# A change to a kernel

A Trainium2 kernel in raw Bass. Each change is traced through the code before it is run; then its result is given, and at the end why.

## The inputs

From the reference program:

~~~python
kernel_name = 'mk_adj_resnorm_d4_adj_r2_85d72c'
~~~

The reference program's inputs, by name, type and shape:

~~~text
x: float32 [8, 1024, 128]
adj: float32 [1024, 1024]
L0_gnn_g_w: float32 [257]
L0_gnn_g_b: float32 []
L0_gnn_weight: float32 [128, 128]
L0_gnn_bias: float32 [128]
L1_gnn_w: float32 [128, 128]
L1_gnn_a_src: float32 [128]
L1_gnn_a_dst: float32 [128]
L2_gnn_Theta1: float32 [640, 128]
L2_gnn_bias: float32 [128]
L3_gnn_weight_1: float32 [128, 128, 7]
~~~

## The kernel

This version passes the check below. Parts that the changes do not touch are left out, as marked.

~~~python
from contextlib import ExitStack
import concourse.bass as bass
from concourse import mybir
ALU = mybir.AluOpType
ACT = mybir.ActivationFunctionType
F32 = mybir.dt.float32
F32R = mybir.dt.float32r
BF16 = mybir.dt.bfloat16
P = 128
S = 2
EPS = 1e-5
SLOPE = 0.2
FAR = -1e30
def gnn_kernel(
    nc: bass.Bass,
    x: bass.AP,
    adj: bass.AP,
    g_w: bass.AP,
    g_b: bass.AP,
    w_rel: bass.AP,
    b_rel: bass.AP,
    w_att: bass.AP,
    a_src: bass.AP,
    a_dst: bass.AP,
    theta: bass.AP,
    b_cheb: bass.AP,
    w_conv: bass.AP,
    out: bass.AP,
):
    B, N, D = x.shape
    NB = N // P
    PAIRS = B // S
    K_CHEB = theta.shape[0] // D
    K_CONV = w_conv.shape[2]
    assert D == P and w_att.shape == (D, D) and K_CHEB == 5 and K_CONV == 7 and NB == 8
    x_v = x.rearrange("(q s) (ib p) d -> q s p ib d", s=S, p=P)
    out_v = out.rearrange("(q s) (ib p) d -> q s p ib d", s=S, p=P)
    adj_v = adj.rearrange("(nb p) w -> nb p w", p=P)
    adj_c = adj.rearrange("(nb p) (wb c) -> wb p nb c", p=P, c=P)
    early = nc.dram_tensor("after_relation", (B, N, D), F32, kind="Internal").ap()
    early_v = early.rearrange("(q s) (ib p) d -> q s p ib d", s=S, p=P)
    mid = nc.dram_tensor("after_attention", (B, N, D), F32, kind="Internal").ap()
    mid_v = mid.rearrange("(q s) (ib p) d -> q s p ib d", s=S, p=P)
    dst_row = nc.dram_tensor("dst_row", (S, N), F32, kind="Internal").ap()
    shift_row = nc.dram_tensor("shift_row", (S, 2, N), F32, kind="Internal").ap()
    def wait(eng, sem, value):
        if not isinstance(value, int) or value > 0:
            eng.wait_ge(sem, value)
    ctx = ExitStack()
    with ctx:
        def sb(name, shape, dt=F32, c=ctx):
            return c.enter_context(nc.sbuf_tensor(name, shape, dt))
        def psum(name, shape, c=ctx):
            return c.enter_context(nc.psum_tensor(name, shape, F32))
        def sem(name, c=ctx):
            return c.enter_context(nc.semaphore(name))
        at_hi = sb("at_hi", [P, NB, N], F32R)
        at_lo = sb("at_lo", [P, NB, N], F32R)
        ident = sb("ident", [P, P])
        eps_t = sb("eps_t", [P, S * NB])
        half_t = sb("half_t", [P, S * NB])
        xin = sb("xin", [P, NB, S, D])
        x_in = [sem(f"x_in{s}") for s in range(S)]
        mid_in = sem("mid_in")
        w_all = sb("w_all", [P, K_CONV * D])
        theta_in = sem("theta_in")
        with ExitStack() as c12:
            mask_n = sb("mask_n", [P, NB, N], BF16, c12)
            mask_t = sb("mask_t", [P, NB, N], BF16, c12)
            w0 = sb("w0", [P, D + 2], F32, c12)
            w1 = sb("w1", [P, D + 2], F32, c12)
            w_r = sb("w_r", [P, 1], F32, c12)
            gb = sb("gb", [P, 1], F32, c12)
            g_i = sb("g_i", [P, 1], F32, c12)
            bias0 = sb("bias0", [P, D], F32, c12)
            h_ext = sb("h_ext", [P, S, NB, D + 1], F32, c12)
            with ExitStack() as c:
                a_in = sb("a_in", [P, NB, N], F32, c)
                att_w_t = sb("att_w_t", [P, D], F32, c)
                a_sd = sb("a_sd", [P, 2], F32, c)
                tp = psum("tp", [P, 4, 512], c)
                tw = psum("tw", [P, 512], c)
                td = psum("td", [P, 512], c)
                adj_in = [sem(f"adj_in{n}", c) for n in range(NB)]
                w_in = sem("w_in", c)
                g_in = sem("g_in", c)
                att_in = sem("att_in", c)
                zeroed = sem("zeroed", c)
                made = sem("made", c)
                t_ready = sem("t_ready", c)
                hi_done = sem("hi_done", c)
                lo_done = sem("lo_done", c)
                wt_ready = sem("wt_ready", c)
                wt_done = sem("wt_done", c)
                wsd_ready = sem("wsd_ready", c)
                block = c.enter_context(nc.Block())
                @block.sync
                def _(sp):
                    for n in range(NB):
                        sp.dma_start(a_in[:, n, :], adj_v[n]).then_inc(adj_in[n], 16)
                    for s in range(S):
                        sp.dma_start(xin[:, :, s, :], x_v[0, s]).then_inc(x_in[s], 16)
                    sp.dma_start(w0[:, 0:D], w_rel).then_inc(w_in, 16)
                    col = g_w.rearrange("(n a) -> n a", a=1)
                    sp.dma_start(w0[:, D:D + 1], col[D:2 * D, :]).then_inc(w_in, 16)
                    sp.dma_start(w0[:, D + 1:D + 2], col[0:D, :]).then_inc(w_in, 16)
                    sp.dma_start(w_r[:], g_w[2 * D:2 * D + 1].partition_broadcast(P)).then_inc(w_in, 16)
                    sp.dma_start(gb[:], g_b.rearrange("(a b) -> a b", a=1)[0].partition_broadcast(P)).then_inc(w_in, 16)
                    sp.dma_start(bias0[:], b_rel.partition_broadcast(P)).then_inc(w_in, 16)
                    sp.dma_start(g_i[:], col[D:2 * D, :]).then_inc(w_in, 16)
                    sp.wait_ge(w_in, 16 * 7)
                @block.gpsimd
                def _(pool):
                    pool.memset(ident[:], 0.0).then_inc(zeroed, 1)
                    pool.wait_ge(zeroed, 1)
                    pool.affine_select(out=ident[:], in_=ident[:], compare_op=ALU.not_equal, fill=1.0,
                                       base=0, pattern=[[-1, P]], channel_multiplier=1).then_inc(made, 1)
                    pool.memset(eps_t[:], EPS)
                    pool.memset(half_t[:], -0.5)
                    pool.memset(h_ext[:, :, :, D:D + 1], 1.0)
                @block.tensor
                def _(pe):
                    pe.wait_ge(made, 1)
                    pe.wait_ge(att_in, 64)
                    nc.tensor.transpose(tw[:, 0:P], w1[:, 0:D], ident[:]).then_inc(wt_ready, 1)
                    for h in range(2):
                        for jb in range(NB):
                            u = h * NB + jb
                            if u >= 4:
                                pe.wait_ge(lo_done, u - 3)
                            for k in range(4):
                                ib = h * 4 + k
                                if jb == 0:
                                    pe.wait_ge(adj_in[ib], 16)
                                last = nc.tensor.transpose(tp[:, u % 4, k * P:(k + 1) * P],
                                                           a_in[:, ib, jb * P:(jb + 1) * P], ident[:])
                            last.then_inc(t_ready, 1)
                    pe.wait_ge(wt_done, 1)
                    nc.tensor.matmul(td[:, 0:2], att_w_t[:], a_sd[:], start=True, stop=True).then_inc(wsd_ready, 1)
                @block.scalar
                def _(act):
                    act.dma_start(w1[:, 0:D], w_att).then_inc(att_in, 16)
                    act.dma_start(a_sd[:, 0:1], a_src.rearrange("(n a) -> n a", a=1)).then_inc(att_in, 16)
                    act.dma_start(a_sd[:, 1:2], a_dst.rearrange("(n a) -> n a", a=1)).then_inc(att_in, 16)
                    act.dma_start(w1[:, D:D + 1], a_dst.rearrange("(n a) -> n a", a=1)).then_inc(att_in, 16)
                    act.wait_ge(wt_ready, 1)
                    nc.scalar.activation(att_w_t[:], tw[:, 0:P], ACT.Copy).then_inc(wt_done, 1)
                    for u in range(2 * NB):
                        h, jb = u // NB, u % NB
                        act.wait_ge(t_ready, u + 1)
                        nc.scalar.activation(at_hi[:, jb, h * 512:(h + 1) * 512], tp[:, u % 4, :],
                                             ACT.Copy).then_inc(hi_done, 1)
                    act.wait_ge(wsd_ready, 1)
                    nc.scalar.activation(w1[:, D:D + 2], td[:, 0:2], ACT.Copy)
                @block.vector
                def _(dve):
                    def mask(n):
                        dve.wait_ge(adj_in[n], 16)
                        nc.vector.tensor_scalar(mask_n[:, n, :], a_in[:, n, :], 0.0, FAR, ALU.is_le, ALU.mult)
                    for n in range(NB // 2):
                        mask(n)
                    for u in range(2 * NB):
                        h, jb = u // NB, u % NB
                        if h == 1 and jb % 2 == 0:
                            mask((NB + jb) // 2)
                        half = slice(h * 512, (h + 1) * 512)
                        dve.wait_ge(hi_done, u + 1)
                        nc.vector.tensor_tensor(at_lo[:, jb, half], tp[:, u % 4, :],
                                                at_hi[:, jb, half].bitcast(F32), ALU.subtract).then_inc(lo_done, 1)
            with ExitStack() as c:
                TILES = 4
                x0 = sb("x0", [P, NB, S, D], F32, c)
                x1 = sb("x1", [P, S, NB, D], F32, c)
                x_t = sb("x_t", [P, S, N], F32, c)
                v_f = sb("v_f", [P, NB, S, D], F32, c)
                v_hi = sb("v_hi", [P, NB, S, D], F32R, c)
                v_lo = sb("v_lo", [P, NB, S, D], F32R, c)
                s_j = sb("s_j", [P, NB, S, 1], F32, c)
                x_sum = sb("x_sum", [P, S, 2], F32, c)
                mix = sb("mix", [P, S, D], F32, c)
                row = sb("row", [P, S, D], F32, c)
                stats = sb("stats", [P, S, NB, 6], F32, c)
                stats1 = sb("stats1", [P, NB, 6], F32, c)
                means = sb("means", [P, NB], F32, c)
                apart = sb("apart", [P, NB], F32, c)
                apart2 = sb("apart2", [P, NB], F32, c)
                between = sb("between", [P, NB], F32, c)
                within = sb("within", [P, NB], F32, c)
                within_e = sb("within_e", [P, NB], F32, c)
                dev = sb("dev", [P, NB], F32, c)
                root_dev = sb("root_dev", [P, NB], F32, c)
                m_rs = sb("m_rs", [P, NB], F32, c)
                four = sb("four", [P, 4, NB], F32, c)
                rs0 = sb("rs0", [P, S, NB], F32, c)
                rs1 = sb("rs1", [P, NB], F32, c)
                nm0 = sb("nm0", [P, S, NB], F32, c)
                nm1 = sb("nm1", [P, NB], F32, c)
                e_sd = sb("e_sd", [P, S, NB, 2], F32, c)
                e_d2 = sb("e_d2", [P, S, NB], F32, c)
                e_d8 = sb("e_d8", [P, S, NB], F32, c)
                top = sb("top", [P, S, NB], F32, c)
                z_t = sb("z_t", [P, S, NB], F32, c)
                m_t = sb("m_t", [P, S, NB], F32, c)
                shift = sb("shift", [P, S, 2, NB], F32, c)
                dst_bc = sb("dst_bc", [P, N], F32, c)
                shift_bc = sb("shift_bc", [P, S, 2, N], F32, c)
                junk = sb("junk", [P, N], BF16, c)
                pt = sb("pt", [P, TILES, N], F32, c)
                r_den = sb("r_den", [P, NB], F32, c)
                RING = 5
                ring = psum("ring", [P, RING, 512], c)
                att = psum("att", [P, 3, 512], c)
                GROUPS = [(0, 3), (3, 3), (6, 2)]
                LAG = 4
                kinds = ["a"] * 4 + ["d"] * 6 + ["d"] + ["d"] * NB + ["a"] * 5 + ["a"] * 5
                U_T, U_V, U_S, U_Y, U_H = 0, 4, 10, 11, 19
                UNITS = len(kinds)
                SLOTS = UNITS + 1
                assert SLOTS % RING == 0
                REL = {k: kinds.count(k) for k in "ad"}
                order = [kinds[:u + 1].count(kinds[u]) for u in range(UNITS)]
                unit_ready = sem("unit_ready", c)
                freed = {"a": sem("freed_by_scalar", c), "d": sem("freed_by_vector", c)}
                v_hi_done = sem("v_hi_done", c)
                stats0_ready = sem("stats0_ready", c)
                nm0_ready = sem("nm0_ready", c)
                x1_ready = [sem(f"x1_ready{s}", c) for s in range(S)]
                saved = sem("saved", c)
                stored = [sem(f"stored{s}", c) for s in range(S)]
                x1_in = [sem(f"x1_in{s}", c) for s in range(S)]
                dst_out = sem("dst_out", c)
                dst_in = sem("dst_in", c)
                shift_ready = sem("shift_ready", c)
# ... lines 234 to 239 left out
                att_free = sem("att_free", c)
                stats1_ready = sem("stats1_ready", c)
                nm1_ready = sem("nm1_ready", c)
                x2_ready = [sem(f"x2_ready{s}", c) for s in range(S)]
                step = sem("step", c)
                pool_step = sem("pool_step", c)
                block = c.enter_context(nc.Block())
                def v_view(bank, n):
                    return ring[:, bank, 0:n * (D + 2)].rearrange("p (k c) -> p k c", c=D + 2)
                @block.sync
                def _(sp):
                    def dst_to_row(p, s):
                        sp.wait_ge(freed["a"], p * REL["a"] + order[U_H + 5 * s + 4])
                        sp.dma_start(dst_row[s].rearrange("(ib p) -> p ib", p=P), e_sd[:, s, :, 1],
                                     allow_slow_non_contiguous=True).then_inc(dst_out, 16)
                    def spread_dst(p, s):
                        sp.wait_ge(dst_out, p * (16 * S) + (16 * s + 16))
                        sp.dma_start(dst_bc[:], dst_row[s].partition_broadcast(P)).then_inc(dst_in, 16)
                    def shift_to_row(p, s):
                        sp.wait_ge(shift_ready, p * S + (s + 1))
                        for k in range(2):
                            sp.dma_start(shift_row[s, k].rearrange("(ib p) -> p ib", p=P), shift[:, s, k, :],
                                         allow_slow_non_contiguous=True).then_inc(shift_out, 16)
                    def spread_shift(p, s):
                        sp.wait_ge(shift_out, p * (32 * S) + (32 * s + 32))
                        for k in range(2):
                            sp.dma_start(shift_bc[:, s, k, :],
                                         shift_row[s, k].partition_broadcast(P)).then_inc(shift_in[s], 16)
                    def store(p, s):
                        sp.wait_ge(x2_ready[s], p + 1)
                        sp.dma_start(mid_v[p, s], x1[:, s, :, :]).then_inc(stored[s], 16)
                    def save(p):
                        for s in range(S):
                            sp.wait_ge(x1_ready[s], p * 2 + 2)
                            sp.dma_start(early_v[p, s], x0[:, :, s, :]).then_inc(saved, 16)
                        sp.wait_ge(saved, p * (16 * S) + 16 * S)
                    def residual(p, s):
                        wait(sp, stored[s], p * 16)
                        sp.dma_start(x1[:, s, :, :], early_v[p, s]).then_inc(x1_in[s], 16)
                    def reload(p):
                        sp.wait_ge(v_hi_done, (p - 1) * (2 * 3) + 1)
                        for s in range(S):
                            sp.dma_start(xin[:, :, s, :], x_v[p, s]).then_inc(x_in[s], 16)
                    def steady(p, more):
                        if more:
                            reload(p + 2)
                        shift_to_row(p, 1)
                        spread_shift(p, 1)
                        save(p + 1)
                        dst_to_row(p + 1, 0)
                        spread_dst(p + 1, 0)
                        store(p, 0)
                        residual(p + 1, 0)
                        dst_to_row(p + 1, 1)
                        shift_to_row(p + 1, 0)
                        spread_dst(p + 1, 1)
                        spread_shift(p + 1, 0)
                        store(p, 1)
                        residual(p + 1, 1)
                    reload(1)
                    save(0)
                    for s in range(S):
                        residual(0, s)
                    dst_to_row(0, 0)
                    spread_dst(0, 0)
                    dst_to_row(0, 1)
                    shift_to_row(0, 0)
                    spread_dst(0, 1)
                    spread_shift(0, 0)
                    with sp.Fori(0, PAIRS - 2) as p:
                        steady(p, True)
                    steady(PAIRS - 2, False)
                    shift_to_row(PAIRS - 1, 1)
                    spread_shift(PAIRS - 1, 1)
                    sp.dma_start(w_all[:, 0:K_CHEB * D].rearrange("p (k o) -> p k o", o=D),
                                 theta.rearrange("(k f) o -> f k o", f=D)).then_inc(theta_in, 16)
                    for s in range(S):
                        sp.dma_start(xin[:, :, s, :], mid_v[0, s]).then_inc(mid_in, 16)
                    for s in range(S):
                        store(PAIRS - 1, s)
                    for s in range(S):
                        sp.wait_ge(stored[s], 16 * PAIRS)
                @block.tensor
                def _(pe):
                    def bank(p, u):
                        before = u - RING
                        if before < 0:
                            before = before + SLOTS
                            p = p - 1
                        if before == UNITS:
                            before -= RING
                        if not (isinstance(p, int) and p < 0):
                            wait(pe, freed[kinds[before]], p * REL[kinds[before]] + order[before])
                        return u % RING
                    def transposes(p, u, s, src):
                        for half in range(2):
                            if src is x0:
                                pe.wait_ge(x1_ready[s], p * 2 + (half + 1))
                            b = bank(p, u + half)
                            for k in range(4):
                                last = nc.tensor.transpose(ring[:, b, k * P:(k + 1) * P],
                                                           src[:, half * 4 + k, s, :], ident[:])
                            last.then_inc(unit_ready, 1)
                    def project(p, u, u_t, s, w):
                        wait(pe, freed["a"], p * REL["a"] + order[u_t + 1])
                        for g, (b0, n) in enumerate(GROUPS):
                            b = bank(p, u + g)
                            for k in range(n):
                                last = nc.tensor.matmul(v_view(b, n)[:, k, :], x_t[:, s, (b0 + k) * P:(b0 + k + 1) * P],
                                                        w[:], start=True, stop=True)
                            last.then_inc(unit_ready, 1)
# ... lines 351 to 382 left out
                    def turn(p, s):
                        transposes(p, U_H + 5 * s, s, x0)
                    def heads(p, s):
                        project(p, U_H + 5 * s + 2, U_H + 5 * s, s, w1)
# ... lines 387 to 422 left out
                def _(act):
                    def copy_t(p, u, s, total=False):
                        for half in range(2):
                            act.wait_ge(unit_ready, p * UNITS + (u + half + 1))
                            nc.scalar.activation(x_t[:, s, half * 512:(half + 1) * 512], ring[:, (u + half) % RING, :],
                                                 ACT.Copy,
                                                 accum_out=x_sum[:, s, half:half + 1] if total else None
                                                 ).then_inc(freed["a"], 1)
                    def relation(p):
                        for s in range(S):
                            copy_t(p, U_T + 2 * s, s, total=True)
                        for s in range(S):
                            for g, (b0, n) in enumerate(GROUPS):
                                u = U_V + 3 * s + g
                                act.wait_ge(unit_ready, p * UNITS + (u + 1))
                                src = v_view(u % RING, n)[:, :, 0:D]
                                nc.scalar.activation(v_f[:, b0:b0 + n, s, :], src, ACT.Copy)
                                nc.scalar.activation(v_hi[:, b0:b0 + n, s, :], src, ACT.Copy,
                                                     scale=w_r[:, 0:1]).then_inc(v_hi_done, 1)
                    def heads(p, s):
                        u = U_H + 5 * s
                        for g, (b0, n) in enumerate(GROUPS):
                            act.wait_ge(unit_ready, p * UNITS + (u + 2 + g + 1))
                            src = v_view((u + 2 + g) % RING, n)
                            nc.scalar.activation(h_ext[:, s, b0:b0 + n, 0:D], src[:, :, 0:D], ACT.Copy)
                            nc.scalar.activation(e_sd[:, s, b0:b0 + n, :], src[:, :, D:D + 2],
                                                 ACT.Copy).then_inc(freed["a"], 1)
                    def norm0(p, s):
                        act.wait_ge(nm0_ready, p * S + (s + 1))
                        for ib in range(NB):
                            last = nc.scalar.activation(x0[:, ib, s, :], x0[:, ib, s, :], ACT.Identity,
                                                        bias=nm0[:, s, ib:ib + 1], scale=rs0[:, s, ib:ib + 1])
                            if ib % 4 == 3:
                                last.then_inc(x1_ready[s], 1)
                    def norm1(p, s):
                        act.wait_ge(nm1_ready, p * S + (s + 1))
                        for ib in range(NB):
                            last = nc.scalar.activation(x1[:, s, ib, :], x1[:, s, ib, :], ACT.Identity,
                                                        bias=nm1[:, ib:ib + 1], scale=rs1[:, ib:ib + 1])
                        last.then_inc(x2_ready[s], 1)
                    def expo(p, s, b0, b1):
                        for jb in range(b0, b1):
                            act.wait_ge(masked, p * (S * NB) + (s * NB + jb + 1))
                            nc.scalar.activation(pt[:, jb % TILES, :], pt[:, jb % TILES, :], ACT.Exp,
                                                 bias=e_d2[:, s, jb:jb + 1]).then_inc(exp_done, 1)
                    def steady(p, more):
                        expo(p, 0, 0, NB)
                        norm0(p + 1, 0)
                        copy_t(p + 1, U_H, 0)
                        expo(p, 1, 0, 1)
                        heads(p + 1, 0)
                        expo(p, 1, 1, 2)
                        norm0(p + 1, 1)
                        expo(p, 1, 2, 4)
                        norm1(p, 0)
                        copy_t(p + 1, U_H + 5, 1)
                        expo(p, 1, 4, NB)
                        heads(p + 1, 1)
                        if more:
                            relation(p + 2)
                        norm1(p, 1)
                    relation(0)
                    for s in range(S):
                        norm0(0, s)
                        copy_t(0, U_H + 5 * s, s)
                        heads(0, s)
                    relation(1)
                    with act.Fori(0, PAIRS - 2) as p:
                        steady(p, True)
                    steady(PAIRS - 2, False)
                    expo(PAIRS - 1, 0, 0, NB)
                    expo(PAIRS - 1, 1, 0, 4)
                    norm1(PAIRS - 1, 0)
                    expo(PAIRS - 1, 1, 4, NB)
                    norm1(PAIRS - 1, 1)
                @block.vector
                def _(dve):
                    count = [0]
                    def link(ins):
                        count[0] += 1
                        ins.then_inc(step, 1)
                        dve.wait_ge(step, count[0])
                    def restart():
                        dve.sem_clear(step)
                        count[0] = 0
                    def project(p):
                        for s in range(S):
                            for g, (b0, n) in enumerate(GROUPS):
                                u = U_V + 3 * s + g
                                src = v_view(u % RING, n)
                                dve.wait_ge(v_hi_done, p * (2 * 3) + (s * 3 + g + 1))
                                nc.vector.scalar_tensor_tensor(
                                    out=v_lo[:, b0:b0 + n, s, :], in0=src[:, :, 0:D], scalar=w_r[:, 0:1],
                                    in1=v_hi[:, b0:b0 + n, s, :].bitcast(F32), op0=ALU.mult, op1=ALU.subtract)
                                nc.vector.tensor_copy(s_j[:, b0:b0 + n, s, :], src[:, :, D + 1:D + 2]).then_inc(freed["d"], 1)
                    def sums(p):
                        dve.wait_ge(unit_ready, p * UNITS + (U_S + 1))
                        src = ring[:, U_S % RING, :].rearrange("p (k s d) -> p k s d", k=2, s=S)
                        for t in range(S):
                            nc.vector.scalar_tensor_tensor(out=mix[:, t, :], in0=src[:, 0, t, :], scalar=g_i[:, 0:1],
                                                           in1=ident[:], op0=ALU.mult, op1=ALU.add)
                        link(nc.vector.tensor_tensor(row[:], src[:, 1, :, :],
                                                     bias0[:].unsqueeze(1).broadcast_to([P, S, D]), ALU.add))
                        nc.vector.scalar_tensor_tensor(out=row[:], in0=src[:, 0, :, :], scalar=gb[:, 0:1],
                                                       in1=row[:], op0=ALU.mult, op1=ALU.add).then_inc(freed["d"], 1)
                        dve.wait_ge(freed["d"], p * REL["d"] + order[U_S])
                    def row_sum(p, ib):
                        u = U_Y + ib
                        if ib == 0:
                            wait(dve, saved, p * (16 * S))
                        dve.wait_ge(unit_ready, p * UNITS + (u + 1))
                        nc.vector.tensor_tensor(x0[:, ib, :, :], ring[:, u % RING, 0:S * D].rearrange("p (s d) -> p s d", s=S),
                                                row[:], ALU.add).then_inc(freed["d"], 1)
                    def row_stats(p, ib):
                        dve.wait_ge(freed["d"], p * REL["d"] + order[U_Y + ib])
                        for s in range(S):
                            last = nc.vector.bn_stats(stats[:, s, ib, :], x0[:, ib, s, :])
                        if ib == NB - 1:
                            last.then_inc(stats0_ready, 1)
                    def maximum(p, s, b0=0, b1=NB):
                        if b0 == 0:
                            dve.wait_ge(dst_in, p * (16 * S) + (16 * s + 16))
                            nc.vector.tensor_scalar(e_d2[:, s, :], e_sd[:, s, :, 1], SLOPE, None, ALU.mult)
                            nc.vector.tensor_scalar(e_d8[:, s, :], e_sd[:, s, :, 1], 1.0 - SLOPE, None, ALU.mult)
                        for ib in range(b0, b1):
                            link(nc.vector.tensor_tensor_reduce(junk[:], mask_n[:, ib, :], dst_bc[:], 1.0,
                                                                3 * FAR, ALU.add, ALU.max, top[:, s, ib:ib + 1]))
                        if b1 < NB:
                            return
                        src = e_sd[:, s, :, 0]
                        link(nc.vector.tensor_tensor(z_t[:, s, :], src, top[:, s, :], ALU.add))
                        link(nc.vector.scalar_tensor_tensor(out=m_t[:, s, :], in0=z_t[:, s, :], scalar=SLOPE,
                                                            in1=z_t[:, s, :], op0=ALU.mult, op1=ALU.max))
                        nc.vector.tensor_tensor(shift[:, s, 0, :], src, m_t[:, s, :], ALU.subtract)
                        nc.vector.scalar_tensor_tensor(out=shift[:, s, 1, :], in0=src, scalar=SLOPE, in1=m_t[:, s, :],
                                                       op0=ALU.mult, op1=ALU.subtract).then_inc(shift_ready, 1)
                    def leaky(p, s, jb):
                        if jb == 0:
                            dve.wait_ge(shift_in[s], p * 32 + 32)
                        dve.wait_ge(tile_free, p * (S * NB) + (s * NB + jb + 1))
                        nc.vector.scalar_tensor_tensor(out=pt[:, jb % TILES, :], in0=shift_bc[:, s, 0, :],
                                                       scalar=e_d8[:, s, jb:jb + 1], in1=shift_bc[:, s, 1, :],
                                                       op0=ALU.add, op1=ALU.max).then_inc(leaky_done, 1)
                    def mask(p, s, jb):
                        tile = pt[:, jb % TILES, :]
                        dve.wait_ge(leaky_done, p * (S * NB) + (s * NB + jb + 1))
                        nc.vector.tensor_tensor(tile, tile, mask_t[:, jb, :], ALU.add).then_inc(masked, 1)
                    def scores(p, s, b0, b1):
                        for jb in range(b0, b1 + 1):
                            if jb < b1:
                                leaky(p, s, jb)
                            if jb > b0:
                                mask(p, s, jb - 1)
                    def finish(p, s):
                        dve.wait_ge(tile_free, p * (S * NB) + (s * NB + NB + TILES))
                        dve.wait_ge(x1_in[s], p * 16 + 16)
                        for g, (b0, n) in enumerate(GROUPS):
                            src = att[:, g, 0:n * (D + 1)].rearrange("p (k c) -> p k c", c=D + 1)
                            last = nc.vector.reciprocal(r_den[:, b0:b0 + n], src[:, :, D])
                        link(last)
                        for g, (b0, n) in enumerate(GROUPS):
                            for k in range(n):
                                last = nc.vector.scalar_tensor_tensor(
                                    out=x1[:, s, b0 + k, :], in0=att[:, g, k * (D + 1):k * (D + 1) + D],
                                    scalar=r_den[:, b0 + k:b0 + k + 1], in1=x1[:, s, b0 + k, :], op0=ALU.mult, op1=ALU.add)
                        last.then_inc(att_free, 1)
                        dve.wait_ge(att_free, p * S + (s + 2))
                        for ib in range(NB):
                            last = nc.vector.bn_stats(stats1[:, ib, :], x1[:, s, ib, :])
                        last.then_inc(stats1_ready, 1)
                    project(0)
                    sums(0)
                    for ib in range(NB):
                        row_sum(0, ib)
                        row_stats(0, ib)
                    for jb in range(NB):
                        nc.vector.tensor_scalar(mask_t[:, jb, :], at_hi[:, jb, :].bitcast(F32), 0.0, FAR,
                                                ALU.is_le, ALU.mult)
                    maximum(0, 0)
                    project(1)
                    restart()
                    def steady(p, more):
                        scores(p, 0, 0, 2)
                        sums(p + 1)
                        maximum(p, 1)
                        for n in range(NB // 2):
                            leaky(p, 0, n + 2)
                            row_sum(p + 1, 2 * n)
                            mask(p, 0, n + 2)
                            row_stats(p + 1, 2 * n)
                            if n == NB // 2 - 1:
                                scores(p, 0, 6, 7)
                            row_sum(p + 1, 2 * n + 1)
                            row_stats(p + 1, 2 * n + 1)
                        scores(p, 0, 7, NB)
                        scores(p, 1, 0, 2)
                        finish(p, 0)
                        scores(p, 1, 2, NB)
                        maximum(p + 1, 0)
                        if more:
                            project(p + 2)
                        finish(p, 1)
                        restart()
                    with dve.Fori(0, PAIRS - 2) as p:
                        steady(p, True)
                    steady(PAIRS - 2, False)
                    scores(PAIRS - 1, 0, 0, 2)
                    maximum(PAIRS - 1, 1)
                    scores(PAIRS - 1, 0, 2, NB)
                    scores(PAIRS - 1, 1, 0, 2)
                    finish(PAIRS - 1, 0)
                    scores(PAIRS - 1, 1, 2, NB)
                    finish(PAIRS - 1, 1)
                @block.gpsimd
                def _(pool):
                    def link(ins):
                        ins.then_inc(pool_step, 1)
                        pool.wait_ge(pool_step, 1)
                        pool.sem_clear(pool_step)
                    def root(st, rs, nm, done):
                        tt = pool.tensor_tensor
                        tt(apart[:], st[:, :, 1], st[:, :, 4], ALU.subtract)
                        tt(within[:], st[:, :, 2], st[:, :, 5], ALU.add)
                        link(tt(means[:], st[:, :, 1], st[:, :, 4], ALU.add))
                        tt(within_e[:], within[:], four[:, 1, :], ALU.add)
                        link(tt(apart2[:], apart[:], apart[:], ALU.mult))
                        link(tt(between[:], apart2[:], four[:, 0, :], ALU.mult))
                        link(tt(dev[:], within_e[:], between[:], ALU.add))
                        link(tt(root_dev[:], dev[:], half_t[:, 0:NB], ALU.pow))
                        tt(rs, root_dev[:], four[:, 2, :], ALU.mult)
                        link(tt(m_rs[:], means[:], root_dev[:], ALU.mult))
                        tt(nm, m_rs[:], four[:, 3, :], ALU.mult).then_inc(done, 1)
                    def relation(p):
                        pool.wait_ge(stats0_ready, p + 1)
                        for s in range(S):
                            root(stats[:, s, :, :], rs0[:, s, :], nm0[:, s, :], nm0_ready)
                    def finish(p, s):
                        pool.wait_ge(stats1_ready, p * S + (s + 1))
                        root(stats1[:], rs1[:], nm1[:], nm1_ready)
                    for n, value in enumerate((D / 4, D * EPS, D ** 0.5, -D ** 0.5 / 2)):
                        last = pool.memset(four[:, n, :], value)
                    link(last)
                    relation(0)
                    with pool.Fori(0, PAIRS - 1) as p:
                        relation(p + 1)
                        for s in range(S):
                            finish(p, s)
                    for s in range(S):
                        finish(PAIRS - 1, s)
        with ExitStack() as c:
            a_hi = sb("a_hi", [P, NB, N], F32R, c)
            a_lo = sb("a_lo", [P, NB, N], F32R, c)
            STAGE = 3
            a_in = sb("a_part", [P, STAGE, NB, P], F32, c)
            xb = sb("xb", [P, NB, S, D], F32, c)
            x_t = sb("x_t3", [P, NB, S, D], F32, c)
            z_hi = sb("z_hi", [P, 2, NB, S, D], F32R, c)
            z_lo = sb("z_lo", [P, 2, NB, S, D], F32R, c)
            y_t = sb("y_t3", [P, S, D], F32, c)
            w2 = sb("w2", [P, 3, D], F32, c)
            w3 = sb("w3", [P, 4, D], F32, c)
            bias2 = sb("bias2", [P, S, D], F32, c)
            stats = sb("stats3", [P, 2, S, 6], F32, c)
            mv = sb("mv3", [P, 2, S, 2], F32, c)
            var_e = sb("var_e3", [P, 2, S], F32, c)
            rs = sb("rs3", [P, 2, S], F32, c)
            RING = 8
            ring = psum("ring3", [P, RING, 512], c)
            HOPS = (2, 3)
            kinds, base = [], []
            for hops in HOPS:
                base.append(len(kinds))
                kinds += ["a"] * (NB // 2) + ["d"] * (NB * (1 + hops))
            UNITS = len(kinds)
            assert UNITS % RING == 0
            REL = {k: kinds.count(k) for k in "ad"}
            order = [kinds[:u + 1].count(kinds[u]) for u in range(UNITS)]
            SPLITS = NB * sum(HOPS)
# ... lines 701 to 718 left out
            BLOCKS = len(HOPS) * NB
            @block.sync
            def _(sp):
                def load_x(q):
                    for s in range(S):
                        sp.dma_start(xin[:, :, s, :], mid_v[q, s]).then_inc(mid_in, 16)
                def store(q, b0=0, b1=NB):
                    sp.wait_ge(normed, q * BLOCKS + (BLOCKS - NB + b1))
                    for s in range(S):
                        sp.dma_start(out_v[q, s][:, b0:b1, :], xb[:, b0:b1, s, :]).then_inc(stored, 16)
                for s in range(S):
                    sp.dma_start(bias2[:, s, :], b_cheb.partition_broadcast(P)).then_inc(bias_in, 16)
                for n in range(NB):
                    if n >= STAGE:
                        sp.wait_ge(a_lo_done, n - STAGE + 1)
                    sp.dma_start(a_in[:, n % STAGE, :, :], adj_c[n]).then_inc(adj_in[n % STAGE], 16)
                with sp.Fori(0, PAIRS - 1) as q:
                    sp.wait_ge(copied, q + 1)
                    load_x(q + 1)
                    store(q)
                store(PAIRS - 1, 0, NB - 2)
                store(PAIRS - 1, NB - 2, NB)
                sp.wait_ge(stored, 16 * S * (PAIRS + 1))
            @block.tensor
            def _(pe):
                def bank(q, u):
                    before = u - RING
                    if before < 0:
                        before, q = before + UNITS, q - 1
                    if not (isinstance(q, int) and q < 0):
                        wait(pe, freed[kinds[before]], q * REL[kinds[before]] + order[before])
                    return u % RING
                def times_w(q, b, ib, w, start):
                    for s in range(S):
                        last = nc.tensor.matmul(ring[:, b, s * D:(s + 1) * D], x_t[:, ib, s, :], w,
                                                start=start, stop=(start or s == S - 1))
                    return last
                def layer(q, n, src, a_h, a_l, w):
                    u = base[n]
                    def transposes(t):
                        if n == 0 and t == 0:
                            pe.wait_ge(mid_in, q * (16 * S) + 16 * S)
                        if n == 1:
                            pe.wait_ge(normed, q * BLOCKS + (2 * t + 2))
                        b = bank(q, u + t)
                        for k in range(2):
                            for s in range(S):
                                last = nc.tensor.transpose(ring[:, b, (k * S + s) * P:(k * S + s + 1) * P],
                                                           src[:, 2 * t + k, s, :], ident[:])
                        last.then_inc(unit_ready, 1)
                    for t in range(NB // 2):
                        transposes(t)
                    u += NB // 2
                    if isinstance(q, int) and q == 0:
                        pe.wait_ge((w2_ready, w3_ready)[n], 1)
                    for ib in range(NB):
                        if ib % 2 == 0:
                            wait(pe, freed["a"], q * REL["a"] + order[base[n] + ib // 2])
                        b = bank(q, u + ib)
                        times_w(q, b, ib, w[:, 0, :], True).then_inc(unit_ready, 1)
                    for hop in range(HOPS[n]):
                        u += NB
                        for ib in range(NB):
                            if isinstance(q, int) and q == 0 and n == 0 and hop == 0:
                                pe.wait_ge(a_lo_done, ib + 1)
                            b = bank(q, u + ib)
                            for jb in range(NB):
                                if ib == 0:
                                    wait(pe, freed["d"], q * REL["d"] + order[u - NB + jb])
                                for k, (a, z) in enumerate(((a_h, z_hi), (a_h, z_lo), (a_l, z_hi))):
                                    nc.tensor.matmul(ring[:, b, 0:S * D], a[:, jb, ib * P:(ib + 1) * P],
                                                     z[:, hop % 2, jb, :, :].rearrange("p s d -> p (s d)"),
                                                     start=(jb == 0 and k == 0), stop=False)
                            times_w(q, b, ib, w[:, hop + 1, :], False).then_inc(unit_ready, 1)
                def pair(q):
                    layer(q, 0, xin, a_hi, a_lo, w2)
                    layer(q, 1, xb, at_hi, at_lo, w3)
                pair(0)
                with pe.Fori(1, PAIRS) as q:
                    pair(q)
            @block.scalar
            def _(act):
                def split_graph(i):
                    act.wait_ge(adj_in[i % STAGE], 16 * (i // STAGE + 1))
                    nc.scalar.activation(a_hi[:, :, i * P:(i + 1) * P], a_in[:, i % STAGE, :, :],
                                         ACT.Copy).then_inc(a_hi_done, 1)
                def layer(q, n):
                    u = base[n]
                    for t in range(NB // 2):
                        act.wait_ge(unit_ready, q * UNITS + (u + t + 1))
                        nc.scalar.activation(x_t[:, 2 * t:2 * t + 2, :, :].rearrange("p k s d -> p (k s d)"),
                                             ring[:, (u + t) % RING, :], ACT.Copy).then_inc(freed["a"], 1)
                    u += NB // 2
                    for k in range(HOPS[n]):
                        opening = isinstance(q, int) and q == 0 and n == 0 and k == 0
                        for ib in range(NB):
                            if opening and ib == NB // 2:
                                split_graph(0)
                            act.wait_ge(unit_ready, q * UNITS + (u + ib + 1))
                            nc.scalar.activation(z_hi[:, k % 2, ib, :, :].rearrange("p s d -> p (s d)"),
                                                 ring[:, (u + ib) % RING, 0:S * D], ACT.Copy).then_inc(split_hi, 1)
                        u += NB
                        if opening:
                            for i in range(1, NB):
                                split_graph(i)
                        if n == 0 and k == 0:
                            wait(act, stored, q * (16 * S))
                            nc.scalar.activation(xb[:], xin[:], ACT.Copy).then_inc(copied, 1)
                def pair(q):
                    layer(q, 0)
                    layer(q, 1)
                act.wait_ge(w2_ready, 1)
                act.dma_start(w_all[:], w_conv.rearrange("i o k -> i (o k)")).then_inc(conv_in, 16)
                pair(0)
                with act.Fori(1, PAIRS) as q:
                    pair(q)
            @block.vector
            def _(dve):
                count = [0]
                def link(ins):
                    count[0] += 1
                    ins.then_inc(step, 1)
                    dve.wait_ge(step, count[0])
                def weights():
                    dve.wait_ge(theta_in, 16)
                    th = w_all[:, 0:K_CHEB * D].rearrange("p (k o) -> p k o", o=D)
                    nc.vector.tensor_tensor(w2[:, 1, :], th[:, 1, :], th[:, 3, :], ALU.add)
                    link(nc.vector.tensor_tensor(w2[:, 0, :], th[:, 2, :], th[:, 4, :], ALU.add))
                    link(nc.vector.tensor_tensor(w2[:, 2, :], th[:, 0, :], w2[:, 0, :], ALU.subtract))
                    nc.vector.tensor_scalar(w2[:, 0, :], w2[:, 0, :], 2.0, None, ALU.mult).then_inc(w2_ready, 1)
                    dve.wait_ge(conv_in, 16)
                    cv = w_all[:].rearrange("p (o k) -> p k o", k=K_CONV)
                    nc.vector.tensor_copy(w3[:, 3, :], cv[:, 0, :])
                    for k in range(3):
                        last = nc.vector.tensor_tensor(w3[:, 2 - k, :], cv[:, 1 + k, :], cv[:, 4 + k, :], ALU.add)
                    last.then_inc(w3_ready, 1)
                def stats_of(ib):
                    for s in range(S):
                        last = nc.vector.bn_stats(stats[:, ib % 2, s, :], xb[:, ib, s, :])
                    link(last)
                    for s in range(S):
                        last = nc.vector.bn_aggr(mv[:, ib % 2, s, :], stats[:, ib % 2, s, :])
                    last.then_inc(mv_ready, 1)
                def norm(q, n, ib):
                    dve.wait_ge(rs_ready, q * BLOCKS + (n * NB + ib + 1))
                    for s in range(S):
                        last = nc.vector.tensor_scalar(xb[:, ib, s, :], xb[:, ib, s, :], mv[:, ib % 2, s, 0:1],
                                                       rs[:, ib % 2, s:s + 1], ALU.subtract, ALU.mult)
                    last.then_inc(normed, 1)
                def split_graph(i):
                    dve.wait_ge(a_hi_done, i + 1)
                    nc.vector.tensor_tensor(a_lo[:, :, i * P:(i + 1) * P], a_in[:, i % STAGE, :, :],
                                            a_hi[:, :, i * P:(i + 1) * P].bitcast(F32),
                                            ALU.subtract).then_inc(a_lo_done, 1)
                def layer(q, n):
# ... lines 874 to 889 left out
                    for ib in range(NB):
# ... lines 891 to 894 left out
                        if n == 0:
                            nc.vector.tensor_tensor(y_t[:], got, bias2[:], ALU.add).then_inc(freed["d"], 1)
                            dve.wait_ge(freed["d"], q * REL["d"] + order[u + ib])
                            link(nc.vector.scalar_tensor_tensor(out=xb[:, ib, :, :].rearrange("p s d -> p (s d)"),
                                                                in0=y_t[:].rearrange("p s d -> p (s d)"), scalar=0.0,
                                                                in1=xb[:, ib, :, :].rearrange("p s d -> p (s d)"),
                                                                op0=ALU.max, op1=ALU.add))
                        else:
                            nc.vector.tensor_tensor(xb[:, ib, :, :], got, xb[:, ib, :, :], ALU.add).then_inc(freed["d"], 1)
                            dve.wait_ge(freed["d"], q * REL["d"] + order[u + ib])
                        stats_of(ib)
# ... lines 906 to 908 left out
                def pair(q):
                    layer(q, 0)
                    layer(q, 1)
                    dve.sem_clear(step)
                    count[0] = 0
# ... lines 914 to 919 left out
            def _(pool):
                def roots(q):
                    for n in range(BLOCKS):
                        k = n % 2
                        pool.wait_ge(mv_ready, q * BLOCKS + (n + 1))
                        pool.tensor_tensor(var_e[:, k, :], mv[:, k, :, 1], eps_t[:, 0:S], ALU.add).then_inc(pool_step, 1)
                        pool.wait_ge(pool_step, 1)
                        pool.sem_clear(pool_step)
                        pool.tensor_tensor(rs[:, k, :], var_e[:, k, :], half_t[:, 0:S], ALU.pow).then_inc(rs_ready, 1)
                with pool.Fori(0, PAIRS) as q:
                    roots(q)
_INS = ['x', 'adj', 'L0_gnn_g_w', 'L0_gnn_g_b', 'L0_gnn_weight', 'L0_gnn_bias', 'L1_gnn_w', 'L1_gnn_a_src',
        'L1_gnn_a_dst', 'L2_gnn_Theta1', 'L2_gnn_bias', 'L3_gnn_weight_1']
_OUTS = [((8, 1024, 128), 'float32')]
def kernel(**inputs):
# ... lines 935 to 940 left out
    for name in _INS:
        a = _np.ascontiguousarray(inputs[name]).reshape(_np.shape(inputs[name]) or (1,))
        arrays[f"in_{name}_dram"] = a
        args.append(nc.dram_tensor(f"in_{name}_dram", a.shape, _mybir.dt.from_np(a.dtype), kind="ExternalInput").ap())
    for i, (shape, dtype) in enumerate(_OUTS):
        dt = _mybir.dt.from_np(_np.dtype(dtype))
        args.append(nc.dram_tensor(f"out_{i}_dram", shape, dt, kind="ExternalOutput").ap())
# ... lines 948 to 952 left out
~~~

## The check

Each version is built for the chip and then run in the instruction-level simulator with its race detector on. The run must end, and the outputs must be finite and agree with the reference within bounds. A version can fail by a data race, a semaphore race, a deadlock, NaN or inf, wrong values, a read of memory that it has not written, or a refusal by the build. The simulator fills memory that was never written with NaN and refuses most reads of bytes that still belong to an earlier tile.

## Change 1, to the kernel above

~~~diff
--- before.py
+++ after.py
@@ -297,11 +297,11 @@
                         store(p, 1)
                         residual(p + 1, 1)
                     reload(1)
-                    save(0)
-                    for s in range(S):
-                        residual(0, s)
                     dst_to_row(0, 0)
                     spread_dst(0, 0)
+                    save(0)
+                    for s in range(S):
+                        residual(0, s)
                     dst_to_row(0, 1)
                     shift_to_row(0, 0)
                     spread_dst(0, 1)
@@ -491,10 +491,9 @@
                         steady(p, True)
                     steady(PAIRS - 2, False)
                     expo(PAIRS - 1, 0, 0, NB)
-                    expo(PAIRS - 1, 1, 0, 4)
-                    norm1(PAIRS - 1, 0)
-                    expo(PAIRS - 1, 1, 4, NB)
-                    norm1(PAIRS - 1, 1)
+                    expo(PAIRS - 1, 1, 0, NB)
+                    for s in range(S):
+                        norm1(PAIRS - 1, s)
                 @block.vector
                 def _(dve):
                     count = [0]
~~~

### Trace

1. The hunks in order.
   - Hunk 1, SP prologue: `dst_to_row(0, 0)` and `spread_dst(0, 0)` move ahead of `save(0)` and the two `residual(0, s)`. It touches `e_sd`, `dst_row`, `dst_bc`, `x0`, `early`, `x1` and semaphores freed["a"], `dst_out`, `dst_in`, `x1_ready`, `saved`, `x1_in`.
   - Hunk 2, ACT tail: `expo(PAIRS - 1, 1, 0, 4)`, `norm1(.., 0)`, `expo(.., 4, NB)`, `norm1(.., 1)` becomes all eight exps of s=1, then both `norm1`. It touches `pt`, `e_d2`, `x1`, `nm1`, `rs1`, `nm1_ready`, `masked`, `exp_done`, `x2_ready`.

2. Hunk 1, can SP now block on something that `save(0)` used to release? `dst_to_row(0, 0)` waits freed["a"] for order[U_H + 4] = order[23] = 4 + 5 = 9. ACT gives 4 in `relation(0)`, 2 in `copy_t(0, 19, 0)` and 3 in `heads(0, 0)`, which is 9. Before that stands `norm0(0, 0)`, fed by pool `relation(0)` and DVE `row_stats`. The DVE gate `wait(dve, saved, p * (16 * S))` is 0 for p=0 and emits nothing. ACT reaches 9 without `saved`.

3. Hunk 1, were orders borrowed from the old position? `row_sum(1, 0)` overwrites `x0` only after `saved` >= 32, an explicit wait. `finish` waits `x1_in[s]` itself. `dst_out` holds exactly 16 when `spread_dst(0, 0)` waits for 16, since `dst_to_row(0, 1)` is still issued later. `dst_bc` is next written by `spread_dst(0, 1)`, behind `shift_to_row(0, 0)`, whose `shift_ready` >= 1 follows DVE's `maximum(0, 0)` reads. Those lines close hunk 1.

4. Hunk 2, do the exps still get their tiles? `expo(3, 1, 4, 8)` (B=8, PAIRS=4) waits `masked` up to 3*16 + 8 + 8 = 64. DVE produces these in `scores(3, 1, 2, NB)`, after `finish(3, 0)`. That `finish` waits `tile_free`, `x1_in`, `step` and `att_free`, none of which ACT's `norm1` increments. The interior of `attend` on PE is left out; no printed line ties it to `norm1`. No cycle appears.

5. Hunk 2, what kept the single `rs1` and `nm1` of s=0 alive? They are `[P, NB]`, with no s index. Pool `finish(3, 0)` writes them and raises `nm1_ready` to 7; `norm1(3, 0)` reads them as `bias=nm1[:, ib:ib + 1], scale=rs1[:, ib:ib + 1]`. Pool `finish(3, 1)` overwrites them after `pool.wait_ge(stats1_ready, 8)`. No pool wait names `x2_ready`.
   Before the change the order was indirect. The eighth increment of `stats1_ready` comes from DVE `finish(3, 1)`, which waits `tile_free` 3*16 + 8 + 8 + 4 = 68, that is, the last tile of s=1 consumed. That tile needs the exp of jb=7, issued on ACT after `norm1(3, 0)`. The Trainium skill's PSUM page says ScalarE's queue is strict FIFO, so that exp's completion stood behind the reads.

6. After the change, does any edge replace it? The exp of jb=7 is issued before `norm1(3, 0)`. Once it is done: PE consumes the tile, `tile_free` reaches 68, DVE `finish(3, 1)` runs, `stats1_ready` reaches 8, and pool `root` writes `rs1` and `nm1`. None of these steps follows ACT's eight activations of `norm1(3, 0)`. `finish`'s other waits are `x1_in[1]`, set by `residual(3, 1)` in `steady(2, False)`, and DVE's own `att_free` and `step`; none of these follows them. So pool's write and ACT's read are unordered.

7. Is `stats1` exposed too? DVE `finish(3, 1)` rewrites it by `bn_stats(stats1[:, ib, :], ...)`, while pool `finish(3, 0)` reads it in `root`. Formerly pool's read preceded `nm1_ready` 7, on which `norm1(3, 0)` waited, and then exps 4 to 7. Now ACT waits on `nm1_ready` only after the exps, so that chain is gone as well: a second write-after-read with no order.

8. Does the steady loop keep its chain? `steady` is untouched: `norm1(p, 0)` precedes `expo(p, 1, 4, NB)`, and `norm1(p, 1)` precedes the next `expo(p + 1, 0, ..)`. Only the last pair is hit. In `x1` the two batches use disjoint s, and `x2_ready[s]` still follows each `norm1`.

9. Weighing. Hunk 1 is a legal reordering. Hunk 2 removes the only printed order between s=0's use of `stats1`, `nm1`, `rs1` and their rewriting for s=1. The values may well come out right, because ACT's eight short activations probably finish before DVE and pool reach the rewrite, but the missing order exists on every schedule and the race detector is on. The forecast is a data race in the last pair, on `stats1` first or on `rs1`/`nm1`. The unseen lines of `attend` are the only remaining doubt.

Verdict before the run: it fails with a data race (chance of passing: 5 in 100).

### Result

The version failed with a data race.

~~~text
RaceCondition: Single-core race (core 0)
WRITE(stats1) without proper synchronization with prior op READ(stats1) which is Pool instruction #172, but this WRITE is only synchronized with Pool instructions through #169.
Prior Instruction I-2985 :  PL TensorTensor out=[dt.float32@means_set:[[8, 128], [1, 8]]] in=[dt.float32@stats1_set+1:[[48, 128], [6, 8]], dt.float32@stats1_set+4:[[48, 128], [6, 8]]] op=AluOpType.add  update:S[pool_step]++1
Current Instruction I-2809 : DVE BNStats wait:S[att_free]>=9 out=[dt.float32@stats1_set:[[48, 128], [1, 6]]] in=[dt.float32@x1_set+1024:[[2048, 128], [1, 128]]] 
~~~

## Trying a fix

Step 7 found it: `att_free` >= 9 marks DVE `finish(3, 1)`, whose `stats1` write knows Pool only through #169, not the `means` read #172. A repair needs DVE to await `nm1_ready` 7 and, for step 6's `rs1`/`nm1`, Pool to await `x2_ready[0]` 4.

~~~diff
--- before.py
+++ after.py
@@ -632,4 +632,5 @@
                     finish(PAIRS - 1, 0)
                     scores(PAIRS - 1, 1, 2, NB)
+                    dve.wait_ge(nm1_ready, PAIRS * S - 1)
                     finish(PAIRS - 1, 1)
                 @block.gpsimd
@@ -668,4 +669,6 @@
                             finish(p, s)
                     for s in range(S):
+                        if s > 0:
+                            pool.wait_ge(x2_ready[s - 1], PAIRS)
                         finish(PAIRS - 1, s)
         with ExitStack() as c:
~~~

`nm1_ready` 7 follows Pool's reads of `stats1`, and `x2_ready[0]` 4 follows ACT's reads of `rs1` and `nm1`, so both rewrites are ordered. The new risk is a deadlock: ACT's `norm1(3, 0)` needs only the s=1 exps and `nm1_ready` 7, and neither needs the delayed finishes. Eight stays the last count of `nm1_ready`, and it comes after 7. A left-out line remains the doubt. Chance of passing: 93 in 100.

The patched version passed the check.

The pass confirms that the last pair's missing order is restored without touching hunk 1 or the merged exps; nothing was run on a chip. It cures the fault. The Pool wait was never tested alone, and no message named `rs1` or `nm1`. The DVE wait stands earlier than it must: DVE's reciprocals and `x1` sums of s=1 now wait too, where only `bn_stats` had to. The two waits are also not the only repair: by the printed code, one DVE wait for `x2_ready[0]` 4 before that `bn_stats` would follow both Pool's reads of `stats1` and ACT's reads of `rs1` and `nm1`; it was not run.

## Why change 1 failed

A rewrite needs an order after the earlier read. The Trainium skill's overview page supports this: engines run in parallel, and unsynced access to the same memory is a real hazard. Before the change, the place of `norm1(3, 0)` ahead of the last four exps supplied that order.

On a chip the order would be missing too. For the `stats1` pair, wrong values need Pool to lag well behind DVE; not run.

The trace in hindsight. The forecast was right, by the right cause. Step 7 decided it, and the message reports the pair that it named. Steps 5 and 6 found the same gap for `rs1` and `nm1`; the message does not name it, and the patched version closes it with the wait on `x2_ready`. One wording in step 6 is too strong: "DVE's own `att_free`". The eight finishes give 8, and the wait is for 9, so one increment comes from lines not printed. Steps 4 to 6 lean on PE lines that are left out; the message settles that nothing there ordered the `stats1` pair.

To carry over. When a wait or an access is moved later on one engine's queue, list every buffer whose reuse was ordered only through the work that stood behind it, including buffers that the moved instructions never touch.
